# Preparation of the sorted expert-input buffers in DRAM for the mixture-of-experts stage, with the synchronisation that belonged to it

A Trainium2 kernel in raw Bass, reviewed for correctness before it was run.

## The reference

~~~python
import numpy as np
import jax
import jax.numpy as jnp
def _softmax(x, axis=-1):
    return jax.nn.softmax(x, axis=axis)
def _gelu(x):
    return jax.nn.gelu(x, approximate=True)
def _silu(x):
    return jax.nn.silu(x)
def _sigmoid(x):
    return jax.nn.sigmoid(x)
def _layernorm(x, axis=-1, eps=1e-05):
    m = jnp.mean(x, axis=axis, keepdims=True)
    v = jnp.var(x, axis=axis, keepdims=True)
    return (x - m) / jnp.sqrt(v + eps)
def _scatter_add(tgt, idx, src, axis=0):
    return tgt.at[idx].add(src)
def _segment_sum(src, seg, n):
    return jax.ops.segment_sum(src, seg, n)
kernel_name = 'mk_gps_d1_gnn_r8_08c565'
def setup_inputs(seed: int=0):
    np.random.seed(seed)
    _w = jnp.asarray
    def _rec_inputs():
        import jax
        import jax.numpy as jnp
        _gk = jax.random.key(seed)
        x = -0.0006008 + 1.001 * jax.random.normal(jax.random.fold_in(_gk, 1), (6250, 256), jnp.float32)
        src = jax.random.randint(jax.random.fold_in(_gk, 2), (100000,), 0, 6250, jnp.int32)
        dst = jax.random.randint(jax.random.fold_in(_gk, 3), (100000,), 0, 6250, jnp.int32)
        _o = jnp.argsort(dst, stable=True)
        src = src[_o]
        dst = dst[_o]
        edge_attr_64 = 5.96457e-05 + 0.999887 * jax.random.normal(jax.random.fold_in(_gk, 12), (100000, 64), jnp.float32)
        node_vec1 = jax.random.uniform(jax.random.fold_in(_gk, 13), (6250, 1), jnp.float32, 0.0, 0.999943)
        return (x, src, dst, edge_attr_64, node_vec1)
    x, src, dst, edge_attr_64, node_vec1 = _rec_inputs()
    def _L0_gnn_setup():
        import jax, jax.numpy as jnp
        import numpy as np
        N_NODES = 1250
        N_EDGES = 20000
        IN_FEATS = 256
        E_DIMS = 64
        NEG_SLOPE = 0.01
        key = jax.random.key(seed)
        ks = jax.random.split(key, 8)
        h = jax.random.normal(ks[0], (N_NODES, IN_FEATS), dtype=jnp.float32)
        w = jax.random.normal(ks[1], (N_EDGES, E_DIMS), dtype=jnp.float32)
        snorm_n = jax.random.uniform(ks[2], (N_NODES, 1), dtype=jnp.float32)
        edge_src = jax.random.randint(ks[3], (N_EDGES,), 0, N_NODES, dtype=jnp.int64)
        edge_dst = jax.random.randint(ks[4], (N_EDGES,), 0, N_NODES, dtype=jnp.int64)
        W_self = jax.random.normal(ks[5], (IN_FEATS, IN_FEATS), dtype=jnp.float32) * np.sqrt(2.0 / IN_FEATS)
        W_func = jax.random.normal(ks[6], (IN_FEATS, IN_FEATS), dtype=jnp.float32) * np.sqrt(2.0 / IN_FEATS)
        W_att = jax.random.normal(ks[7], (1, 2 * IN_FEATS + E_DIMS), dtype=jnp.float32) * np.sqrt(2.0 / (2 * IN_FEATS + E_DIMS))
        return {'h': h, 'w': w, 'snorm_n': snorm_n, 'edge_src': edge_src, 'edge_dst': edge_dst, 'W_self': W_self, 'W_func': W_func, 'W_att': W_att}
    _L0_gnn_all = _L0_gnn_setup()
    _L0_gnn_in = {k: v for k, v in _L0_gnn_all.items() if k in ('W_self', 'W_func', 'W_att')}
    del _L0_gnn_all
    def _L0_mix_setup():
        import jax, jax.numpy as jnp
        import numpy as np
        D_MODEL = 256
        NHEAD = 8
        D_HEAD = D_MODEL // NHEAD
        DIM_FF = 1024
        B, L = (4, 2048)
        LN_EPS = 1e-05
        def _layernorm(x, g, b):
            mu = jnp.mean(x, axis=-1, keepdims=True)
            var = jnp.mean((x - mu) ** 2, axis=-1, keepdims=True)
            return (x - mu) * jax.lax.rsqrt(var + LN_EPS) * g + b
        def _phi(x):
            return jnp.where(x > 0, x + 1.0, jnp.exp(x))
        key = jax.random.key(seed)
        ks = jax.random.split(key, 16)
        s_in = 1.0 / np.sqrt(D_MODEL)
        s_ff = 1.0 / np.sqrt(DIM_FF)
        inp = {'x': jax.random.normal(ks[0], (B, L, D_MODEL), dtype=jnp.float32), 'Wq': jax.random.normal(ks[1], (D_MODEL, D_MODEL), dtype=jnp.float32) * s_in, 'bq': jnp.zeros((D_MODEL,), jnp.float32), 'Wk': jax.random.normal(ks[2], (D_MODEL, D_MODEL), dtype=jnp.float32) * s_in, 'bk': jnp.zeros((D_MODEL,), jnp.float32), 'Wv': jax.random.normal(ks[3], (D_MODEL, D_MODEL), dtype=jnp.float32) * s_in, 'bv': jnp.zeros((D_MODEL,), jnp.float32), 'Wo': jax.random.normal(ks[4], (D_MODEL, D_MODEL), dtype=jnp.float32) * s_in, 'bo': jnp.zeros((D_MODEL,), jnp.float32), 'W1': jax.random.normal(ks[5], (D_MODEL, DIM_FF), dtype=jnp.float32) * s_in, 'b1': jnp.zeros((DIM_FF,), jnp.float32), 'W2': jax.random.normal(ks[6], (DIM_FF, D_MODEL), dtype=jnp.float32) * s_ff, 'b2': jnp.zeros((D_MODEL,), jnp.float32), 'ln1_g': jnp.ones((D_MODEL,), jnp.float32), 'ln1_b': jnp.zeros((D_MODEL,), jnp.float32), 'ln2_g': jnp.ones((D_MODEL,), jnp.float32), 'ln2_b': jnp.zeros((D_MODEL,), jnp.float32)}
        return inp
    _L0_mix_all = _L0_mix_setup()
    _L0_mix_in = {k: v for k, v in _L0_mix_all.items() if k in ('Wq', 'bq', 'Wk', 'bk', 'Wv', 'bv', 'Wo', 'bo', 'W1', 'b1', 'W2', 'b2', 'ln1_g', 'ln1_b', 'ln2_g', 'ln2_b')}
    del _L0_mix_all
    def _L0_ffn_setup():
        import jax, jax.numpy as jnp
        import numpy as np
        E, D, H, TOP_K = (6, 256, 256, 2)
        ROUTER_H = D // 2
        key = jax.random.key(seed)
        ks = jax.random.split(key, 12)
        s = 1.0 / np.sqrt(D)
        sh = 1.0 / np.sqrt(H)
        sr = 1.0 / np.sqrt(ROUTER_H)
        return {'features': jax.random.normal(ks[0], (8, 512, D), dtype=jnp.float32), 'router_w1': jax.random.uniform(ks[1], (D, ROUTER_H), jnp.float32, -s, s), 'router_b1': jnp.zeros((ROUTER_H,), jnp.float32), 'router_w2': jax.random.uniform(ks[2], (ROUTER_H, E), jnp.float32, -sr, sr), 'router_b2': jnp.zeros((E,), jnp.float32), 'expert_w1': jax.random.uniform(ks[3], (E, D, H), jnp.float32, -s, s), 'expert_b1': jnp.zeros((E, H), jnp.float32), 'expert_w2': jax.random.uniform(ks[4], (E, H, H), jnp.float32, -sh, sh), 'expert_b2': jnp.zeros((E, H), jnp.float32), 'expert_w3': jax.random.uniform(ks[5], (E, H, D), jnp.float32, -sh, sh), 'expert_b3': jnp.zeros((E, D), jnp.float32)}
    _L0_ffn_all = _L0_ffn_setup()
    _L0_ffn_in = {k: v for k, v in _L0_ffn_all.items() if k in ('router_w1', 'router_b1', 'router_w2', 'router_b2', 'expert_w1', 'expert_b1', 'expert_w2', 'expert_b2', 'expert_w3', 'expert_b3')}
    del _L0_ffn_all
    return {'x': x, 'src': src, 'dst': dst, 'edge_attr_64': edge_attr_64, 'node_vec1': node_vec1, 'L0_gnn_W_self': _L0_gnn_in['W_self'], 'L0_gnn_W_func': _L0_gnn_in['W_func'], 'L0_gnn_W_att': _L0_gnn_in['W_att'], 'L0_mix_Wq': _L0_mix_in['Wq'], 'L0_mix_bq': _L0_mix_in['bq'], 'L0_mix_Wk': _L0_mix_in['Wk'], 'L0_mix_bk': _L0_mix_in['bk'], 'L0_mix_Wv': _L0_mix_in['Wv'], 'L0_mix_bv': _L0_mix_in['bv'], 'L0_mix_Wo': _L0_mix_in['Wo'], 'L0_mix_bo': _L0_mix_in['bo'], 'L0_mix_W1': _L0_mix_in['W1'], 'L0_mix_b1': _L0_mix_in['b1'], 'L0_mix_W2': _L0_mix_in['W2'], 'L0_mix_b2': _L0_mix_in['b2'], 'L0_mix_ln1_g': _L0_mix_in['ln1_g'], 'L0_mix_ln1_b': _L0_mix_in['ln1_b'], 'L0_mix_ln2_g': _L0_mix_in['ln2_g'], 'L0_mix_ln2_b': _L0_mix_in['ln2_b'], 'L0_ffn_router_w1': _L0_ffn_in['router_w1'], 'L0_ffn_router_b1': _L0_ffn_in['router_b1'], 'L0_ffn_router_w2': _L0_ffn_in['router_w2'], 'L0_ffn_router_b2': _L0_ffn_in['router_b2'], 'L0_ffn_expert_w1': _L0_ffn_in['expert_w1'], 'L0_ffn_expert_b1': _L0_ffn_in['expert_b1'], 'L0_ffn_expert_w2': _L0_ffn_in['expert_w2'], 'L0_ffn_expert_b2': _L0_ffn_in['expert_b2'], 'L0_ffn_expert_w3': _L0_ffn_in['expert_w3'], 'L0_ffn_expert_b3': _L0_ffn_in['expert_b3']}
def reference(x, src, dst, edge_attr_64, node_vec1, L0_gnn_W_self, L0_gnn_W_func, L0_gnn_W_att, L0_mix_Wq, L0_mix_bq, L0_mix_Wk, L0_mix_bk, L0_mix_Wv, L0_mix_bv, L0_mix_Wo, L0_mix_bo, L0_mix_W1, L0_mix_b1, L0_mix_W2, L0_mix_b2, L0_mix_ln1_g, L0_mix_ln1_b, L0_mix_ln2_g, L0_mix_ln2_b, L0_ffn_router_w1, L0_ffn_router_b1, L0_ffn_router_w2, L0_ffn_router_b2, L0_ffn_expert_w1, L0_ffn_expert_b1, L0_ffn_expert_w2, L0_ffn_expert_b2, L0_ffn_expert_w3, L0_ffn_expert_b3):
    import jax
    import jax.numpy as jnp
    def _L0_gnn_ref(h, w, snorm_n, edge_src, edge_dst, W_self, W_func, W_att):
        import jax, jax.numpy as jnp
        import numpy as np
        N_NODES = 1250
        N_EDGES = 20000
        IN_FEATS = 256
        E_DIMS = 64
        NEG_SLOPE = 0.01
        N = h.shape[0]
        h_s = h @ W_self.T
        z = h @ W_func.T
        concat_z = jnp.concatenate([z[edge_src], z[edge_dst], w], axis=-1)
        e = jax.nn.leaky_relu(concat_z @ W_att.T, negative_slope=NEG_SLOPE)[:, 0]
        m = jax.ops.segment_max(e, edge_dst, num_segments=N)
        e_exp = jnp.exp(e - m[edge_dst])
        denom = jax.ops.segment_sum(e_exp, edge_dst, num_segments=N)
        alpha = e_exp / denom[edge_dst]
        agg = jax.ops.segment_sum(alpha[:, None] * z[edge_src], edge_dst, num_segments=N)
        h_new = h_s + agg
        deg = jax.ops.segment_sum(jnp.ones_like(e), edge_dst, num_segments=N)
        h_new = jnp.where(deg[:, None] > 0, h_new, h)
        h_new = jax.nn.relu(h_new)
        return h + h_new
    def _L0_mix_ref(x, Wq, bq, Wk, bk, Wv, bv, Wo, bo, W1, b1, W2, b2, ln1_g, ln1_b, ln2_g, ln2_b):
        import jax, jax.numpy as jnp
        import numpy as np
        D_MODEL = 256
        NHEAD = 8
        D_HEAD = D_MODEL // NHEAD
        DIM_FF = 1024
        B, L = (4, 2048)
        LN_EPS = 1e-05
        def _layernorm(x, g, b):
            mu = jnp.mean(x, axis=-1, keepdims=True)
            var = jnp.mean((x - mu) ** 2, axis=-1, keepdims=True)
            return (x - mu) * jax.lax.rsqrt(var + LN_EPS) * g + b
        def _phi(x):
            return jnp.where(x > 0, x + 1.0, jnp.exp(x))
        Bq, Lq, _ = x.shape
        q = (x @ Wq + bq).reshape(Bq, Lq, NHEAD, D_HEAD)
        k = (x @ Wk + bk).reshape(Bq, Lq, NHEAD, D_HEAD)
        v = (x @ Wv + bv).reshape(Bq, Lq, NHEAD, D_HEAD)
        q_phi = _phi(q)
        k_phi = _phi(k)
        kv = jnp.einsum('blhd,blhe->bhde', k_phi, v)
        k_sum = k_phi.sum(axis=1)
        z = 1.0 / (jnp.einsum('blhd,bhd->blh', q_phi, k_sum) + 1e-06)
        out = jnp.einsum('blhd,bhde,blh->blhe', q_phi, kv, z)
        out = out.reshape(Bq, Lq, D_MODEL) @ Wo + bo
        x = _layernorm(x + out, ln1_g, ln1_b)
        ff = jax.nn.relu(x @ W1 + b1) @ W2 + b2
        x = _layernorm(x + ff, ln2_g, ln2_b)
        return x
    def _L0_ffn_ref(features, router_w1, router_b1, router_w2, router_b2, expert_w1, expert_b1, expert_w2, expert_b2, expert_w3, expert_b3):
        import jax, jax.numpy as jnp
        import numpy as np
        E, D, H, TOP_K = (6, 256, 256, 2)
        ROUTER_H = D // 2
        rh = jax.nn.relu(features @ router_w1 + router_b1)
        expert_logits = jax.nn.softmax(rh @ router_w2 + router_b2, axis=-1)
        top_w, top_i = jax.lax.top_k(expert_logits, TOP_K)
        routing_weights = jax.nn.softmax(top_w, axis=-1)
        h1 = jax.nn.relu(jnp.einsum('bsd,edh->bseh', features, expert_w1) + expert_b1)
        h2 = jax.nn.relu(jnp.einsum('bseh,ehf->bsef', h1, expert_w2) + expert_b2)
        expert_out = jnp.einsum('bsef,efo->bseo', h2, expert_w3) + expert_b3
        sel = jnp.take_along_axis(expert_out, top_i[:, :, :, None], axis=2)
        combined = jnp.sum(sel * routing_weights[..., None], axis=2)
        return combined
    xn = _layernorm(x, axis=-1)
    x = x + _L0_gnn_ref(xn, edge_attr_64, node_vec1, src, dst, L0_gnn_W_self, L0_gnn_W_func, L0_gnn_W_att) + _L0_mix_ref(xn[None], L0_mix_Wq, L0_mix_bq, L0_mix_Wk, L0_mix_bk, L0_mix_Wv, L0_mix_bv, L0_mix_Wo, L0_mix_bo, L0_mix_W1, L0_mix_b1, L0_mix_W2, L0_mix_b2, L0_mix_ln1_g, L0_mix_ln1_b, L0_mix_ln2_g, L0_mix_ln2_b)[0]
    x = x + _L0_ffn_ref(_layernorm(x, axis=-1)[None], L0_ffn_router_w1, L0_ffn_router_b1, L0_ffn_router_w2, L0_ffn_router_b2, L0_ffn_expert_w1, L0_ffn_expert_b1, L0_ffn_expert_w2, L0_ffn_expert_b2, L0_ffn_expert_w3, L0_ffn_expert_b3)[0]
    return x
_drawn_inputs = setup_inputs
def setup_inputs(seed=0):
    import zlib
    import numpy as np
    out = dict(_drawn_inputs(seed))
    spreads = {'L0_mix_bq': (0.0, 0.8),
     'L0_mix_bk': (0.0, 0.8),
     'L0_mix_bv': (0.0, 0.1),
     'L0_mix_bo': (0.0, 0.1),
     'L0_mix_b1': (0.0, 0.402),
     'L0_mix_b2': (0.0, 0.292),
     'L0_mix_ln1_g': (1.0, 0.2),
     'L0_mix_ln1_b': (0.0, 0.1),
     'L0_mix_ln2_g': (1.0, 0.2),
     'L0_mix_ln2_b': (0.0, 0.1),
     'L0_ffn_router_b1': (0.0, 0.637),
     'L0_ffn_router_b2': (0.0, 0.421),
     'L0_ffn_expert_b1': (0.0, 0.8),
     'L0_ffn_expert_b2': (0.0, 0.8),
     'L0_ffn_expert_b3': (0.0, 0.337)}
    factors = {'L0_mix_Wq': 8.0,
     'L0_mix_Wk': 8.0,
     'L0_mix_Wv': 8.0,
     'L0_ffn_expert_w1': 3.442,
     'L0_ffn_expert_w2': 2.944}
    for name, (base, spread) in spreads.items():
        noise = np.random.default_rng([zlib.crc32(name.encode()), seed]).standard_normal(out[name].shape)
        drawn = base * np.exp(spread * noise) if base else spread * noise
        out[name] = jnp.asarray(drawn.astype(out[name].dtype))
    for name, factor in factors.items():
        out[name] = (out[name] * factor).astype(out[name].dtype)
    return out
~~~

## The kernel before

This version passed the check below.

Parts that the change does not touch are left out, as marked.

~~~python
from contextlib import ExitStack
import concourse.bass as bass
from concourse import mybir
F32 = mybir.dt.float32
I32 = mybir.dt.int32
U32 = mybir.dt.uint32
BF16 = mybir.dt.bfloat16
F32R = mybir.dt.float32r
ALU = mybir.AluOpType
ACT = mybir.ActivationFunctionType
AX = mybir.AxisListType
N, D = 6250, 256
E, ED = 100000, 64
R = 125
GROUP = 2 * R
GROUPS = N // GROUP
BLOCKS = N // R
LISTS = E // R
KEYS = 8
STEPS = 850
QS, CS = 85, 10
JH = CS // 2
LROW = CS * R
LPAD = -(-(LROW + 2) // 16) * 16
FF = 1024
FC = FF // 128
HEAD = 32
EXPERTS = 6
LO = R
HIS = BLOCKS
PART = 3
ZS = STEPS // GROUPS
HS = 3
SUBS = ((0, 17), (17, ZS))
AHEAD = ZS // 2
SLOTS = 36
TRIO = 6
RIN = [min(TRIO, ZS - TRIO * k) for k in range(-(-ZS // TRIO))]
LIN = [len([q for q in range(QS) if (q + 1) % HS == k]) for k in range(HS)]
CHUNK = 32
SPLIT = 112
ATTRS = 3
AIN = [(GROUPS + ATTRS - 1 - k) // ATTRS for k in range(ATTRS)]
ON_ACT = 8
LN = 6
CBUF = 4
ROTATION = (0, 1, 3, 4, 5, 6)
PRODUCTS = [("blocks", 0, 0), ("blocks", 0, 1)] + [(kind, g, j) for i in range(1, GROUPS + 1) for kind, g, j in
            [("func", i - 1, 0), ("func", i - 1, 1), ("kv", i - 1, 0), ("kv", i - 1, 1)]
            + ([("index", i - 8, 0)] if 8 <= i < 14 else [])] + [("spread", k, h) for k in range(PART) for h in range(2)]
SLOT = {p: n for n, p in enumerate(PRODUCTS)}
READ_BY = {"func": "scored", "kv": "p1_phi", "index": "a_done", "blocks": "spread"}
GIN = [(GROUPS + LN - 1 - k) // LN for k in range(LN)]
XB = 4
FB = 3
PB = 3
FOUT = [(GROUPS + FB - 1 - k) // FB for k in range(FB)]
TOUT = [(GROUPS + XB - 1 - k) // XB for k in range(XB)]
BIG = 1e30
EPS = 1e-5
ROUND = 12582912.0
T = 256
PARTS = (10, 9, 6)
TILES = tuple((2 * GROUP * n + EXPERTS * (T - 1)) // T for n in PARTS)
GROUP0 = tuple(sum(PARTS[:k]) for k in range(len(PARTS)))
TILE0 = tuple(sum(TILES[:k]) for k in range(len(PARTS)))
ALL_TILES = sum(TILES)
PART_OF = [k for k, n in enumerate(PARTS) for _ in range(n)]
TPART = [k for k, n in enumerate(TILES) for _ in range(n)]
FILLS = tuple(-(-T * n // (128 * (GROUPS - 1))) for n in TILES)
# ... lines 71 to 80 left out
def freed(eng, sem, count):
    if not (isinstance(count, int) and count <= 0):
        eng.wait_ge(sem, count)
def repeated(eng, n, body, first=0, peeled=1):
# ... lines 85 to 88 left out
def build(nc, x, src, dst, attr, wselfT, wfuncT, wfunc, att_nodes, att_edge, wq, wk, wv, wo, w1, w2,
          bq, b1, bkv, rowvecs, rw1, rb1, rw2, rb2, ew1, ew2, ew3, eb1, eb2, eb3, out):
    assert STEPS >= LISTS + BLOCKS - 1 and QS * CS == STEPS
    ctx = ExitStack()
    with ctx:
        def sb(name, shape, dt=F32, stack=ctx):
            return stack.enter_context(nc.sbuf_tensor(name, shape, dt))
        sems = {}
        def s(name):
            if name not in sems:
                sems[name] = ctx.enter_context(nc.semaphore(name))
            return sems[name]
        xn_rows = nc.dram_tensor("xn_rows", (N, D), F32).ap()
        xnT_d = nc.dram_tensor("xnT_d", (GROUPS, 128, 2 * GROUP), F32).ap()
        self_rows = nc.dram_tensor("self_rows", (N, D), F32).ap()
        mix_rows = nc.dram_tensor("mix_rows", (N, D), F32).ap()
        func_rows = nc.dram_tensor("func_rows", (N, D), F32).ap()
        ew_d = nc.dram_tensor("ew_d", (LISTS, R), F32).ap()
        blk_d = nc.dram_tensor("blk_d", (STEPS,), I32).ap()
        lr_d = nc.dram_tensor("lr_d", (QS, 2 * LROW), BF16).ap()
        sorted_d = [nc.dram_tensor(f"sorted_d{p}", (n * (GROUPS - 1) * 128, D), F32).ap() for p, n in enumerate(FILLS)]
        y_d = [nc.dram_tensor(f"y_d{p}", (T * n, D), F32).ap() for p, n in enumerate(TILES)]
        def rows_of(t, g):
            v = t.rearrange("(g j p) d -> g p j d", j=2, p=R)
            return v[bass.ds(g, 1)].rearrange("g p j d -> (g p) j d")
        ident = sb("ident", [128, 128])
        bmask = sb("bmask", [128, 128])
# ... lines 116 to 165 left out
        smr = spare[0:1, :].rearrange("p (k q) -> p k q", k=12)
        m_x, zrow = spare[0:R, 0:2 * D].rearrange("p (j n) -> p j n", j=2), spare[:, 2 * D:3 * D]
        m_xr = sb("m_xr", [R, 2, D])[:]
        work = sb("work", [128, 16 * 512])
        def w(k, shape, n=1):
# ... lines 171 to 174 left out
            v = v[:, 0:size]
            if len(shape) == 3:
                v = v.rearrange("p (a b) -> p a b", a=shape[1])
            return v
# ... lines 179 to 201 left out
        NB = 2 * max(PARTS)
# ... lines 203 to 230 left out
        LR0 = SLOTS * (D + 1) - HS * LPAD
        assert LR0 + LPAD >= ATTRS * CHUNK * ED and LR0 >= HS * LPAD
        lr_bc = [wexp[:, LR0 + (k + 1) % HS * LPAD:LR0 + (k + 1) % HS * LPAD + LROW].bitcast(BF16) for k in range(HS)]
        lr_oh = [wexp[:, k * LPAD:k * LPAD + LROW + 2].bitcast(BF16) for k in range(HS)]
# ... lines 235 to 263 left out
        bank = [ctx.enter_context(nc.psum_tensor(f"bank{i}", [128, 512], F32)) for i in range(8)]
# ... lines 265 to 272 left out
        def blocks_of_part(p):
            return range(2 * GROUP0[p], 2 * (GROUP0[p] + PARTS[p]))
        def after_tile(k):
            p = TPART[k]
# ... lines 277 to 279 left out
            z = k - TILE0[p]
            return [b[a] for a in range(max(0, 2 * (z - 2)), max(0, min(2 * (z - 1), len(b))))]
        def last_blocks():
            return blocks_of_part(len(PARTS) - 1)
        assert all(2 * (TILES[p] - 2) >= 2 * PARTS[p - 1] for p in range(1, len(PARTS)))
        block = ctx.enter_context(nc.Block())
        LOADS_EARLY, LOADS_MIX, LOADS_LATE, CONSTS = 7, 20, 3 * EXPERTS, 15
        @block.sync
        def _(sp):
# ... lines 289 to 307 left out
            load("w_in", attn_c[:], att_nodes)
            load("w_in", bk_r[:, 0, :], bkv[:, 0:D].to_broadcast([PART, D]))
            load("w_in", awe[:], att_edge.to_broadcast([R, ED]))
            load("w_in", wfuncT_s[:, :, 0:D], cols(wfuncT))
            attr_in(0)
# ... lines 313 to 326 left out
            def third_in(q):
                freed(sp, s("lr_oh"), q - HS + 1)
                load(f"third_in{(q + 1) % HS}", lr_bc[q % HS], lr_d[q:q + 1].to_broadcast([128, 2 * LROW]))
            for g in range(GROUPS):
                sp.wait_ge(s("normed"), g + 1)
# ... lines 332 to 355 left out
            third_in(HS + 2)
            load("w2_in", w2_s[:], cols(w2))
            third_in(HS + 3)
            load("w2_in", bv_bc[:], bkv[:, D:2 * D].to_broadcast([128, D]))
            load("w2_in", bq_c[:], bq)
            third_in(HS + 4)
            load("w2_in", b1_c[:], b1)
            load("w2_in", rb2_bc[:], rb2.to_broadcast([R, EXPERTS]))
            load("w2_in", rb1_c[:], rb1)
            third_in(HS + 5)
            for k in range(6):
                load("w2_in", rv[:, k, :], rowvecs[k:k + 1, :].to_broadcast([R, D]))
                third_in(HS + 6 + k)
            load("w2_in", eb_c[:, 0], eb1)
            load("w2_in", eb_c[:, 1], eb2)
            third_in(HS + 12)
            load("w2_in", wself_s[:], cols(wselfT))
            third_in(HS + 13)
            load("w2_in", rw1_s[:], cols(rw1))
            load("w2_in", rw2_s[:], rw2)
            for q in range(HS + 14, QS):
                third_in(q)
            for k in range(XB):
                sp.wait_ge(s(f"tiles_out{k}"), 16 * TOUT[k])
            def mix_in(g):
                freed(sp, s("l_self_ps"), g)
                load("m_xnT", xnT_in.rearrange("p c n -> p (c n)"),
                     xnT_d[bass.ds(g, 1)].rearrange("g p n -> (g p) n"))
                freed(sp, s("m_xb"), g)
                load_rows("m_xn", xn_in, rows_of(xn_rows, g))
            def self_out(g):
                sp.wait_ge(s("l_self"), g + 1)
                load_rows("self_out", rows_of(self_rows, g), l_self)
            def mix_out(g):
                sp.wait_ge(s("m_out"), g + 1)
                load_rows("m_stored", rows_of(mix_rows, g), m_o)
            def whole_in(g):
                freed(sp, s("m_out"), g)
                load_rows("m_whole", m_x, rows_of(x, g))
                load_rows("m_whole", m_xr, rows_of(xn_rows, g))
            fill_v = [t.rearrange("(g a p) d -> g p a d", a=FILLS[p], p=128) for p, t in enumerate(sorted_d)]
            mix_in(0)
            def body(i):
                mix_in(i + 1)
                self_out(i)
                if not (isinstance(i, int) and i == 0):
                    mix_out(i - 1)
                whole_in(i)
                if isinstance(i, int) and i == 0:
                    sp.wait_ge(s("zrow"), 1)
                for p, n in enumerate(FILLS):
                    load("filled", fill_v[p][bass.ds(i, 1)].rearrange("g p a d -> (g p) a d"),
                         zrow[:, None, :].to_broadcast([128, n, D]))
            repeated(sp, GROUPS - 1, body)
            self_out(GROUPS - 1)
            mix_out(GROUPS - 2)
            whole_in(GROUPS - 1)
            def group_in(g):
                freed(sp, s("c_t"), g - CBUF + 1)
                freed(sp, s("c_x1"), g - CBUF + 1)
                for to, rows in ((c_self, self_rows), (c_xn, xn_rows), (c_x2, mix_rows)):
                    load_rows(f"group_in{g % CBUF}", to[g % CBUF], rows_of(rows, g))
            sp.wait_ge(s("m_q"), GROUPS)
            sp.wait_ge(s("m_xb"), GROUPS)
            sp.wait_ge(s("m_o_ps"), GROUPS)
            sp.wait_ge(s("self_out"), 32 * GROUPS)
            sp.wait_ge(s("m_stored"), 32 * GROUPS)
            group_in(0)
            group_in(1)
            sp.wait_ge(s("stepped"), STEPS)
            sp.wait_ge(s("summed"), STEPS)
            group_in(2)
            group_in(3)
            mix_out(GROUPS - 1)
            load("b3_in", b3_bc.rearrange("p e n -> p (e n)"), eb3.rearrange("e n -> (e n)")[None, :].to_broadcast([128, EXPERTS * D]))
            for g in range(4, GROUPS):
                if g == GROUPS - 1:
                    sp.wait_ge(s("m_stored"), 32 * (GROUPS + 1))
                group_in(g)
                for n in range(2 * (g - 4), min(2 * (g - 3), LOADS_LATE)):
                    load("wexp_in", wexpv[:, n // EXPERTS, n % EXPERTS], cols((ew1, ew2, ew3)[n // EXPERTS][n % EXPERTS]))
            def tile_in(k):
                p = TPART[k]
                if k == TILE0[p]:
                    sp.wait_ge(s(f"sent{p}"), 16 * 4 * PARTS[p])
                freed(sp, s("g_T"), k - 2)
                z = k - TILE0[p]
                load(f"third_in{k % 3}", g_x[k % 3], sorted_d[p][T * z:T * (z + 1)].rearrange("(j p) d -> p j d", p=128))
            def tile_out(k):
                sp.wait_ge(s("g_y"), k + 1)
                load(f"tiles_out{k % 2}",
                     y_d[TPART[k]][T * (k - TILE0[TPART[k]]):T * (k - TILE0[TPART[k]] + 1)]
                     .rearrange("(j p) d -> p j d", p=128), g_y[k % 2])
            def block_out(b):
                sp.wait_ge(s("o_sum"), b + 1)
                load_rows(f"rows_out{4 + b % 2}", out[R * b:R * (b + 1)], o_out[b % 2])
            sp.wait_ge(s("filled"), 16 * len(PARTS) * (GROUPS - 1))
            sp.wait_ge(s("c_t"), GROUPS)
            for k in range(5):
                tile_in(k)
            for k in range(ALL_TILES):
                if k + 5 < ALL_TILES:
                    tile_in(k + 5)
                tile_out(k)
                for b in after_tile(k):
                    block_out(b)
            for b in last_blocks():
                block_out(b)
            for k in range(2):
                sp.wait_ge(s(f"rows_out{4 + k}"), 32 * (GIN[4 + k] + BLOCKS // 2))
        @block.gpsimd
        def _(pool):
            own = Own(pool, s("pool_own"), 0, 0)
            iota = dict(allow_small_or_imprecise_dtypes=True)
            pool.iota(iota_k[:], [[1, KEYS]], base=0, channel_multiplier=KEYS, **iota).then_inc(s("consts"), 1)
            pool.iota(iota_n, [[1, STEPS]], base=0, channel_multiplier=0, **iota).then_inc(s("consts"), 1)
            pool.iota(iota_s[:], [[1, CS]], base=0, channel_multiplier=CS, **iota).then_inc(s("consts"), 1)
            pool.memset(ones_p[:], 1.0).then_inc(s("consts"), 1)
            pool.memset(ones_row[:], 1.0).then_inc(s("consts"), 1)
            pool.iota(iota_t[:], [[1, 32]], base=0, channel_multiplier=0, **iota).then_inc(s("consts"), 1)
            own.did(pool.memset(ident[:], 0.0))
            own.did(pool.memset(bmask[:], 1.0))
            own.settle()
            pool.affine_select(out=ident[:], in_=ident[:], compare_op=ALU.not_equal, fill=1.0, base=0,
                               pattern=[[-1, 128]], channel_multiplier=1).then_inc(s("consts"), 1)
            bm = bmask[:].rearrange("p (b k) -> p b k", k=HEAD)
            own.did(pool.affine_select(out=bm, in_=bm, compare_op=ALU.is_ge, fill=0.0, base=0,
                                       pattern=[[-HEAD, 128 // HEAD], [0, HEAD]], channel_multiplier=1))
            own.settle()
            pool.affine_select(out=bm, in_=bm, compare_op=ALU.is_ge, fill=0.0, base=HEAD - 1,
                               pattern=[[HEAD, 128 // HEAD], [0, HEAD]],
                               channel_multiplier=-1).then_inc(s("consts"), 1)
            pool.iota(iota_r[:], [[1, R]], base=0, channel_multiplier=0, **iota).then_inc(s("consts"), 1)
            pool.iota(iota_e[:], [[1, EXPERTS]], base=0, channel_multiplier=0, **iota).then_inc(s("consts"), 1)
            pool.memset(ones[:], 1.0).then_inc(s("consts"), 1)
            pool.memset(zeros, 0.0).then_inc(s("consts"), 1)
            pool.memset(eps_c[:], EPS).then_inc(s("consts"), 1)
# ... lines 493 to 495 left out
            for c in range(CS):
                at = bass.IndirectOffsetOnAxis(ap=tab_i[:, 0, c:c + 1], axis=0)
                for d_, s_ in ((src_i, src), (dst_i, dst)):
                    pool.indirect_dma_start(d_[:, c * R:(c + 1) * R], None,
                                            s_.rearrange("(t e) -> t e", e=R), at).then_inc(s("sd_in"), 16)
            pool.wait_ge(s("a_done"), 6)
            def away_of(p):
                freed(pool, s("masked"), 3 * (p - HS + 1))
                pool.tensor_tensor(
                    away[:, p % HS, :].rearrange("p (j n) -> p j n", n=HIS),
                    iota_h[:, None, :].to_broadcast([R, CS, HIS]),
                    a_hi[:, p:p + 1, :].rearrange("p a j -> p j a").to_broadcast([R, CS, HIS]),
                    ALU.subtract).then_inc(s("away"), 1)
            pool.wait_ge(s("turned"), GROUPS)
            for k in range(LN):
                pool.wait_ge(s(f"rows_out{k}"), 32 * GIN[k])
            for p in range(HS):
                away_of(p)
            pool.wait_ge(s("small_out"), 48)
            pool.wait_ge(s("lr_done"), 1)
            for c in range(CS):
                pool.indirect_dma_start(ew_l[:, c * R:(c + 1) * R], None, ew_d,
                                        bass.IndirectOffsetOnAxis(ap=tab_i[:, 0, c:c + 1], axis=0)
                                        ).then_inc(s("ew_in"), 16)
            for p in range(HS, QS):
                away_of(p)
            pool.wait_ge(s("lr_used"), QS)
            for k in range(FB):
                pool.wait_ge(s(f"f_out{k}"), 32 * FOUT[k])
            pool.memset(ring[:, :, D:D + 1], 1.0).then_inc(s("ring_ones"), 1)
            pool.wait_ge(s("ring_ones"), 1)
            def step_rows(n):
                z = n % ZS
                freed(pool, s("stepped"), n - ZS + 1)
                pool.indirect_dma_start(ring[:, z, 0:D], None, func_rows,
                                        bass.IndirectOffsetOnAxis(ap=a_src[:, n // CS, n % CS:n % CS + 1], axis=0)
                                        ).then_inc(s(f"rows_in{z // TRIO}"), 16)
            for n in range(STEPS):
                step_rows(n)
            def send(p):
                pool.wait_ge(s("filled"), 16 * len(PARTS) * (GROUPS - 1))
                pool.wait_ge(s("slots"), p + 1)
                pool.wait_ge(s("normed"), GROUPS + 2 * (GROUP0[p] + PARTS[p]))
                for b in blocks_of_part(p):
                    for k in range(2):
                        pool.indirect_dma_start(sorted_d[p], bass.IndirectOffsetOnAxis(ap=rt_i[:, b, k:k + 1], axis=0),
                                                accv[:, b, 0:D], None).then_inc(s(f"sent{p}"), 16)
            def back(p):
                done = TILE0[p] + TILES[p]
                for k in range(2):
                    pool.wait_ge(s(f"tiles_out{k}"), 16 * (TOUT[k] + (done + 1 - k) // 2))
                for b in blocks_of_part(p):
                    freed(pool, s("o_sum"), b - 3)
                    for k in range(2):
                        pool.indirect_dma_start(o_in[b % 4][:, k], None, y_d[p],
                                                bass.IndirectOffsetOnAxis(ap=rt_i[:, b, k:k + 1], axis=0)
                                                ).then_inc(s(f"rows_in{b % 4}"), 16)
            for p in range(len(PARTS)):
                send(p)
            for p in range(len(PARTS)):
                back(p)
        @block.tensor
        def _(pe):
            def mm(o, l, r, first, last_, **kw):
                return pe.matmul(o, l, r, start=first, stop=last_, **kw)
            pe.wait_ge(s("tab_v"), 1)
            pe.wait_ge(s("consts"), 4)
            for c in range(CS):
                for k in range(KEYS):
                    last = mm(bank[1][0:QS, c:c + 1], below[:, k, c::CS], ones_p[0:LISTS // KEYS, 0:1], k == 0, k == KEYS - 1)
            last.then_inc(s("tab_ps"), 1)
            pe.wait_ge(s("w_in"), 16 * LOADS_EARLY)
            for c in range(2):
                for o in range(2):
                    last = mm(bank[0][:, 2 * c:2 * c + 2], wfunc_s[:, o, c * 128:(c + 1) * 128],
                              attn_c[:, o, :], o == 0, o == 1)
            last.then_inc(s("tab_ps"), 1)
            pe.wait_ge(s("tab_v"), 2)
            pe.wait_ge(s("consts"), 4)
            pe.wait_ge(s("tab_v"), 4)
            pe.wait_ge(s("consts"), CONSTS)
            def its_bank(kind, g, j):
                return bank[ROTATION[SLOT[kind, g, j] % len(ROTATION)]]
            def bank_read(kind, g, j):
                n = SLOT[kind, g, j] - len(ROTATION)
                if n >= 0:
                    was, g0, j0 = PRODUCTS[n]
# ... lines 583 to 658 left out
            def body(i, rows=HS):
                for h in range(rows):
# ... lines 661 to 667 left out
                    for j in range(CS):
                        last = mm(bank[2 + 2 * h][:, PART * j:PART * (j + 1)],
                                  lr_oh[h][0:R, LROW + j * R:LROW + j * R + 128],
                                  s2_p[:, bass.ds(q + j * QS, 1), :].rearrange("p a k -> p (a k)"), True, True)
                    last.then_inc(s("lr_used"), 1)
            repeated(pe, QS // HS, body)
# ... lines 674 to 721 left out
            def down(g, j, h):
                if h == 0:
                    pe.wait_ge(s("m_hread"), g * 8 + 8)
                if j == 0 and h == 0:
                    freed(pe, s("m_z2"), g)
                for f in range(h * FC // 2, (h + 1) * FC // 2):
# ... lines 728 to 827 left out
            def ranks(p):
                n = 2 * PARTS[p] * EXPERTS
                pe.wait_ge(s("r_dve"), 3 * p + 3)
                pe.wait_ge(s("have"), 2)
# ... lines 832 to 835 left out
            for i in range(GROUPS + 4):
# ... lines 837 to 842 left out
                if 0 <= i - 4 < GROUPS:
                    logits(i - 4)
                for p in range(len(PARTS)):
                    if i == GROUP0[p] + PARTS[p] + 4 - (p == len(PARTS) - 1):
                        ranks(p)
            experts = {}
            def choose(k):
                p = TPART[k]
                if k not in experts:
# ... lines 852 to 856 left out
                    for a in range(n):
                        experts[k + a] = values[a]
                return bass.ds(experts[k], 1)
            def tile_turn(k):
                pe.wait_ge(s(f"third_in{k % 3}"), 16 * (2 * AIN[k % 3] + LIN[k % 3] + k // 3 + 1))
# ... lines 862 to 908 left out
        def _(act):
# ... lines 910 to 927 left out
            def func_copy(g, j):
                act.wait_ge(s("func"), 2 * g + j + 1)
                if j == 0:
                    freed(act, s(f"f_out{g % FB}"), 32 * (g // FB))
                act.activation(f_s[g % FB][:, j], bank[ROTATION[SLOT["func", g, j] % len(ROTATION)]][0:R, 0:D],
                               ACT.Copy).then_inc(s("f_done"), 1)
                act.activation(sc[:, :, 2 * g + j], bank[ROTATION[SLOT["func", g, j] % len(ROTATION)]][0:R, D:D + 2],
                               ACT.Copy).then_inc(s("scored"), 1)
            def func_out(g):
# ... lines 937 to 939 left out
            def kv_parts(g, j):
                act.wait_ge(s("p1_kv"), 2 * g + j + 1)
                kv = bank[ROTATION[SLOT["kv", g, j] % len(ROTATION)]][0:R, :]
                freed(act, s("p1_phi"), 2 * (g - 1) + j + 1)
                act.activation(p_exp[:, j], kv[:, 0:D], ACT.Exp).then_inc(s("p1_exp"), 1)
# ... lines 945 to 967 left out
            for k in range(PART):
                for h in range(2):
                    act.activation(s2_p[:, h * JH * QS:(h + 1) * JH * QS, k],
                                   bank[ROTATION[SLOT["spread", k, h] % len(ROTATION)]][0:R, 0:JH * QS],
                                   ACT.Copy).then_inc(s("s2_spread"), 1)
            def sel_sums(i, rows=HS):
# ... lines 974 to 1026 left out
            def clear(a, b):
                return act.activation(acc[:, a:b], zeros[0:R, 0:1].to_broadcast([R, b - a]), ACT.Copy).then_inc(s("soft_in"), 1)
            clear(0, 2 * (LROW + 4))
            m_norm(0)
# ... lines 1031 to 1061 left out
            def route_exp(p):
                n = 2 * PARTS[p]
                act.wait_ge(s("r_dve"), 3 * p + 1)
                act.activation(r_pr[:, 0:n * EXPERTS], r_pr[:, 0:n * EXPERTS], ACT.Exp).then_inc(s("r_act"), 1)
                act.wait_ge(s("r_dve"), 3 * p + 2)
                act.activation(rx[:, 4, 0:n], rx[:, 3, 0:n], ACT.Exp).then_inc(s("r_act"), 1)
            for i in range(GROUPS + 4):
# ... lines 1069 to 1074 left out
                if 0 <= i - 3 < GROUPS:
                    router_relu(i - 3)
                for p in range(len(PARTS)):
                    if i == GROUP0[p] + PARTS[p] + 4 - (p == len(PARTS) - 1):
                        route_exp(p)
            act.wait_ge(s("ln"), 3 * GROUPS)
# ... lines 1081 to 1102 left out
            def act_expert(k):
                p = TPART[k]
                if k not in chosen:
# ... lines 1106 to 1110 left out
                    for a in range(n):
                        chosen[k + a] = values[a]
                return bass.ds(chosen[k], 1)
            for i in range(-3, ALL_TILES):
                if i + 3 < ALL_TILES:
# ... lines 1116 to 1121 left out
        def _(v):
# ... lines 1123 to 1191 left out
            def p1_edges(c):
                h = c % ATTRS
                v.wait_ge(s(f"third_in{h}"), 32 * (c // ATTRS + 1))
                v.tensor_tensor(attr_s[:, h], attr_s[:, h], awe[:, None, :].to_broadcast([R, CHUNK, ED]),
                                ALU.mult).then_inc(s("attr_mul"), 1)
                v.wait_ge(s("attr_mul"), c + 1)
                v.tensor_reduce(ew_n[:, c * CHUNK:(c + 1) * CHUNK], attr_s[:, c % ATTRS], AX.X,
                                ALU.add).then_inc(s("attr_used"), 1)
            def kv_phi(g):
                for j in range(2):
                    v.wait_ge(s("p1_exp"), 4 * g + 2 * j + 2)
                    freed(v, s("p1_sum"), 2 * (g - PB) + j + 1)
                    v.scalar_tensor_tensor(p_phi[g % PB][:, j], p_exp[:, j], 1.0, bank[ROTATION[SLOT["kv", g, j] % len(ROTATION)]][0:R, 0:D], ALU.min,
                                           ALU.add).then_inc(s("p1_phi"), 1)
            def index_rows():
# ... lines 1207 to 1224 left out
            def index_columns(a):
# ... lines 1226 to 1228 left out
                v.tensor_copy(to[:, :, j0:j0 + JH].rearrange("p q j -> p j q"),
                              bank[ROTATION[SLOT["index", a, 0] % len(ROTATION)]][0:R, 0:JH * QS].rearrange("p (j q) -> p j q", q=QS)).then_inc(s("a_done"), 1)
            def segment_starts():
                t.did(v.memset(reset[:, 0:1], 0.0))
# ... lines 1233 to 1330 left out
            def blocks_of(n, count):
                _, values = nc.values_load_multi_w_load_instructions(
                    blk_row[:, bass.ds(n, count)], engines=[mybir.EngineType.DVE], min_val=0, max_val=BLOCKS - 1,
                    skip_runtime_bounds_check_because="tab_i is clamped to BLOCKS - 1 and counts up from 0")
                return values
            def spread_of(own, z, st_, j):
# ... lines 1337 to 1344 left out
            def by_row(z, to, k, op):
                return v.tensor_tensor(to, z, rv[:, k:k + 1, :].to_broadcast([R, 2, D]), op)
            def m_clip(g):
                v.wait_ge(s("m_q"), g + 1)
# ... lines 1349 to 1469 left out
            v.tensor_copy(sm[:, 1:2], b_l[:, 0:1]).then_inc(s("summary"), 1)
            v.tensor_tensor(sm[:, 2:3], dst_f[:, 0:1], dst_f[:, LROW - 1:LROW], ALU.is_equal).then_inc(s("summary"), 1)
            v.tensor_copy(sm[:, 3:4], dst_f[:, 0:1]).then_inc(s("summary"), 1)
            v.tensor_copy(sm[:, 4:5], dst_f[:, LROW - 1:LROW]).then_inc(s("summary"), 1)
            m_attention(0)
            m_biased(0)
            v.wait_ge(s("soft_ps"), 2)
            x_.did(v.tensor_copy(smr[:, 0:5, 0:QS], bank[3][0:1, 0:5 * QS].rearrange("p (k q) -> p k q", q=QS)))
            x_.did(v.memset(smr[:, 5:7, 0:QS], -BIG))
            x_.settle()
            row = lambda k, a, b: smr[:, k, a:b]
            x_.did(v.tensor_tensor(row(7, 1, QS), row(3, 1, QS), row(4, 0, QS - 1), ALU.is_equal))
            x_.settle()
            x_.did(v.tensor_scalar(row(8, 1, QS), row(7, 1, QS), BIG, -BIG, ALU.mult, ALU.add))
            x_.did(v.tensor_tensor(row(9, 1, QS), row(7, 1, QS), row(2, 0, QS - 1), ALU.mult))
            x_.did(v.tensor_tensor(row(10, 1, QS), row(7, 1, QS), row(2, 1, QS), ALU.mult))
            x_.settle()
            x_.did(v.tensor_scalar(row(9, 1, QS), row(9, 1, QS), BIG, -BIG, ALU.mult, ALU.add))
            x_.did(v.tensor_scalar(row(10, 1, QS), row(10, 1, QS), BIG, -BIG, ALU.mult, ALU.add))
            x_.did(v.tensor_tensor(row(0, 0, QS - 1), row(0, 0, QS - 1), row(8, 1, QS), ALU.add))
            x_.did(v.tensor_tensor(row(1, 1, QS), row(1, 1, QS), row(8, 1, QS), ALU.add))
            x_.settle()
            x_.did(v.tensor_tensor_scan(row(5, 1, QS), row(9, 1, QS), row(0, 0, QS - 1), -BIG, ALU.add, ALU.max))
            v.tensor_tensor_scan(smr[:, 6, QS - 2::-1], smr[:, 10, QS - 1:0:-1], smr[:, 1, QS - 1:0:-1], -BIG,
                                 ALU.add, ALU.max).then_inc(s("soft_v"), 1)
            v.wait_ge(s("soft_ps"), 3)
            x_.did(v.tensor_copy(sm[:, 5:7], bank[4][0:QS, 0:2]))
            x_.settle()
            scans(sm[:, 5:6], sm[:, 6:7])
            v.tensor_tensor(e_l, e_l, b_l, ALU.subtract).then_inc(s("soft_v"), 1)
            m_residual(0)
            v.wait_ge(s("p_exp"), 1)
            v.tensor_tensor(t_l, t_l, valid, ALU.mult).then_inc(s("soft_v"), 1)
            m_affine(0)
            m_keep(0)
            v.wait_ge(s("soft_ps"), 4)
            for a in range(2):
                x_.did(v.tensor_copy(a_p[:, :, JH * a:JH * a + JH].rearrange("p q j -> p j q"),
                                     bank[5 + a][0:R, 0:JH * QS].rearrange("p (j q) -> p j q", q=QS)))
            v.memset(mark[:], 0.0).then_inc(s("soft_v"), 1)
            v.memset(zrow, 0.0).then_inc(s("zrow"), 1)
            x_.settle()
            def flat(a):
                return a[:].rearrange("p q c -> p (q c)")
            def one_hot(i, z):
                at = lambda a: flat(a)[:, bass.ds(i * ZS + z, 1)]
                v.tensor_scalar(onehot[:, z % AHEAD, :], iota_r[:], at(a_rel), at(a_p), ALU.is_equal, ALU.mult).then_inc(s("onehot"), 1)
            def sub(i, h):
                z0, z1 = SUBS[h]
                return dict(zip(range(z0, z1), blocks_of(i * ZS + z0, z1 - z0)))
            def steps(i, at, z0, z1):
                for z in range(z0, z1):
                    n = i * ZS + z
                    v.wait_ge(s("stepped"), n + 1)
                    freed(v, s("summed"), n)
                    to = accv[:, bass.ds(at[z], 1), :].rearrange("p b n -> p (b n)")
                    v.tensor_tensor(to, bank[3 + z % 2][0:R, 0:D + 1], to, ALU.add).then_inc(s("summed"), 1)
                    if z + AHEAD < ZS:
                        one_hot(i, z + AHEAD)
                    elif not (isinstance(i, int) and i == GROUPS - 1):
                        one_hot(i + 1, z + AHEAD - ZS)
            def body(i, more=True):
                was = not (isinstance(i, int) and i == 0)
                at = sub(i, 0)
                steps(i, at, 0, 2)
                if was:
                    old = second_half(i - 1)
                    m_scaled2(i - 1, old, 0)
                    m_scaled2(i - 1, old, 1)
                steps(i, at, 2, 3)
                if more:
                    m_clip(i + 1)
                steps(i, at, 3, 4)
                if was:
                    m_gained2(old)
                steps(i, at, 4, 5)
                if more:
                    m_sum(i + 1)
                steps(i, at, 5, 6)
                if was:
                    m_normed2(i - 1, old)
# ... lines 1551 to 1664 left out
            def keep_logits(g):
# ... lines 1666 to 1668 left out
                v.tensor_tensor(lg_b[:, 2 * g:2 * g + 2, :],
                                bank[3 + 4 * (g % 2)][0:R, 256:272].rearrange("p (j n) -> p j n", j=2)[:, :, 0:EXPERTS],
                                rb2_bc[:, None, :].to_broadcast([R, 2, EXPERTS]), ALU.add).then_inc(s("c_lg"), 1)
            def route(p):
                b0, n = 2 * GROUP0[p], 2 * PARTS[p]
                wide = lambda a: a[:, 0:n * EXPERTS].rearrange("p (b k) -> p b k", k=EXPERTS)
                along = lambda a: a[:, 0:n, None].to_broadcast([R, n, EXPERTS])
                each = lambda a: a[:, None, :].to_broadcast([R, n, EXPERTS])
                lg, pr, m = lg_b[:, b0:b0 + n, :], wide(r_pr), wide(r_m)
                row = lambda k: rx[:, k, 0:n]
                v.wait_ge(s("c_lg"), GROUP0[p] + PARTS[p])
                o.did(v.tensor_reduce(row(0), lg, AX.X, ALU.max))
                o.settle()
# ... lines 1682 to 1752 left out
            for i in range(GROUPS + 4):
# ... lines 1754 to 1757 left out
                if 0 <= i - 4 < GROUPS:
                    keep_logits(i - 4)
                for p in range(len(PARTS)):
                    if i == GROUP0[p] + PARTS[p] + 4 - (p == len(PARTS) - 1):
                        route(p)
            picked = {}
            def picked_expert(k):
                p = TPART[k]
                if k not in picked:
# ... lines 1767 to 1770 left out
                    for a in range(n):
                        picked[k + a] = values[a]
                return bass.ds(picked[k], 1)
            v.wait_ge(s("b3_in"), 16)
            def tile_rows(k):
                v.wait_ge(s("g_o"), k + 1)
                freed(v, s(f"tiles_out{k % 2}"), 16 * (TOUT[k % 2] + k // 2))
                v.tensor_tensor(g_y[k % 2], ph(6 + k % 2), b3_bc[:, picked_expert(k), :].to_broadcast([128, 2, D]),
                                ALU.add).then_inc(s("g_y"), 1)
            def combine(b):
# ... lines 1781 to 1809 left out
_INS = ["x", "src", "dst", "attr", "wselfT", "wfuncT", "wfunc", "att_nodes", "att_edge", "wq", "wk", "wv", "wo",
# ... lines 1811 to 1830 left out
def kernel(**inputs):
# ... lines 1832 to 1835 left out
    args = [nc.dram_tensor(f"in_{n}", arrays[n].shape, mybir.dt.from_np(arrays[n].dtype), kind="ExternalInput").ap()
            for n in _INS]
    out = nc.dram_tensor("out_0", (N, D), F32, kind="ExternalOutput").ap()
# ... lines 1839 to 1842 left out
~~~

## The change

The change takes the zero-filling of `sorted_d` out of the mixer loop. About 22 MB of stores go with it, along with the `zrow` memset and the waits on `filled` and `zrow`. Routing scatters each token's row into the slot it owns, and the way back gathers only those slots from `y_d`, so the padding slots need no defined contents. The sync queue then has only the mixer's own traffic in that loop.

~~~diff
--- before.py
+++ after.py
@@ -392,21 +392,15 @@
             def whole_in(g):
                 freed(sp, s("m_out"), g)
                 load_rows("m_whole", m_x, rows_of(x, g))
                 load_rows("m_whole", m_xr, rows_of(xn_rows, g))
-            fill_v = [t.rearrange("(g a p) d -> g p a d", a=FILLS[p], p=128) for p, t in enumerate(sorted_d)]
             mix_in(0)
             def body(i):
                 mix_in(i + 1)
                 self_out(i)
                 if not (isinstance(i, int) and i == 0):
                     mix_out(i - 1)
                 whole_in(i)
-                if isinstance(i, int) and i == 0:
-                    sp.wait_ge(s("zrow"), 1)
-                for p, n in enumerate(FILLS):
-                    load("filled", fill_v[p][bass.ds(i, 1)].rearrange("g p a d -> (g p) a d"),
-                         zrow[:, None, :].to_broadcast([128, n, D]))
             repeated(sp, GROUPS - 1, body)
             self_out(GROUPS - 1)
             mix_out(GROUPS - 2)
             whole_in(GROUPS - 1)
@@ -448,9 +442,8 @@
                      .rearrange("(j p) d -> p j d", p=128), g_y[k % 2])
             def block_out(b):
                 sp.wait_ge(s("o_sum"), b + 1)
                 load_rows(f"rows_out{4 + b % 2}", out[R * b:R * (b + 1)], o_out[b % 2])
-            sp.wait_ge(s("filled"), 16 * len(PARTS) * (GROUPS - 1))
             sp.wait_ge(s("c_t"), GROUPS)
             for k in range(5):
                 tile_in(k)
             for k in range(ALL_TILES):
@@ -532,9 +525,8 @@
                                         ).then_inc(s(f"rows_in{z // TRIO}"), 16)
             for n in range(STEPS):
                 step_rows(n)
             def send(p):
-                pool.wait_ge(s("filled"), 16 * len(PARTS) * (GROUPS - 1))
                 pool.wait_ge(s("slots"), p + 1)
                 pool.wait_ge(s("normed"), GROUPS + 2 * (GROUP0[p] + PARTS[p]))
                 for b in blocks_of_part(p):
                     for k in range(2):
@@ -1506,9 +1498,8 @@
             for a in range(2):
                 x_.did(v.tensor_copy(a_p[:, :, JH * a:JH * a + JH].rearrange("p q j -> p j q"),
                                      bank[5 + a][0:R, 0:JH * QS].rearrange("p (j q) -> p j q", q=QS)))
             v.memset(mark[:], 0.0).then_inc(s("soft_v"), 1)
-            v.memset(zrow, 0.0).then_inc(s("zrow"), 1)
             x_.settle()
             def flat(a):
                 return a[:].rearrange("p q c -> p (q c)")
             def one_hot(i, z):
~~~

## The check

The check is the build for the chip, then a run in the instruction-level simulator with its race detector on. The run must end, and the outputs must be finite and agree with the reference within bounds. The ways it can end:

A. it passes
B. a data race: two accesses to the same memory (SBUF, PSUM or DRAM) that nothing orders, a PSUM bank conflict among them
C. a semaphore race: a wait that different increments can meet, or an increment or clear that is not ordered with a wait and can change what the wait sees
D. deadlock or hang: instructions wait on each other for ever, whether the build finds the cycle, the simulator stops, or the run times out
E. NaN or inf turns up in an output or on the way
F. wrong values: finite, but they differ from the reference by more than the check allows
G. a read of memory that was never written or still holds another tile's data, or an access out of bounds
H. the build refuses the kernel: no space, an operand or instruction that the hardware rules do not allow, or a check of the builder such as low-precision accumulation
I. the chip stops the program with an error

## The review, before the run

**Contents of `sorted_d` (highest risk).** Before the change, two things wrote these DRAM tensors: the zero fill and the scatters in `send`. Only the scatters remain.

Each part scatters `2 * PARTS[p]` blocks, two choices each, `R = 125` rows at a time. That is 5000, 4500 and 3000 rows for `PARTS = (10, 9, 6)`.

The reader is `tile_in`: `sorted_d[p][T * z:T * (z + 1)]`, always 256 whole rows, for every `k in range(ALL_TILES)`. `TILES` is `(500n + 1530) // 256`, which gives 25, 23 and 17. So 6400, 5888 and 4352 rows are read.

The tiles therefore read 16640 rows, of which at most 12500 are ever written. At least 4140 rows are loaded without a writer: 1400, 1388 and 1352 per part. This does not depend on the routing. Uneven expert counts only decide where the gaps lie: in the last tile of an expert, or in whole unused tiles. No shown line masks rows or skips a tile.

The simulator gives such memory NaN, so `g_x[k % 3]` receives NaN rows.

**Where the NaN goes.** The rows are token-major, and `tile_turn` has to turn them before the expert products. Its body is left out. If the turn is evaluated as a product with `ident`, it sums over the token partitions. NaN times 0 is NaN, so one padding row spoils every real token in its 128-row chunk. Those tokens are gathered by `back` and end in `out`.

If the turn is a pure move, NaN stays in its own token. It still passes through the expert products and the `tile_rows` add into `g_y`, and is stored to `y_d`. `back` gathers only the `rt_i` slots, so the final output could then stay finite. In that case only a check of intermediate values would catch it. The argument that padding is never gathered protects the output only in this second case.

**Ordering without `filled`.** The fill and the scatter wrote the same rows, and that wait in `send` ordered them. With the fill gone there is no such conflict. `send` still waits on `slots` and `normed` for `rt_i` and `accv`. `tile_in` still waits on `sent{p}` at `16 * 4 * PARTS[p]`: 2n blocks times 2 DMAs times 16 is 64n, which matches.

**Ordering without `zrow`.** `zrow` shares `spare` with `m_x` and `smr`. In trip 0, `mix_in(1)`, `self_out(0)` and `whole_in(0)` were already issued before the removed wait, so their ordering is unchanged. From trip 1, `mix_out(i - 1)` waits on `m_out`, and `whole_in(i)` has `freed(sp, s("m_out"), g)`. The late `group_in` loads keep their waits on `m_q`, `m_xb`, `m_o_ps`, `self_out` and `m_stored`. The visible code needs no other edge from the memset.

**Semaphore counts.** `filled` and `zrow` were dedicated names. Every visible increment and wait on them is removed together, so none of the visible waits is orphaned. Counts of `m_whole`, `m_stored`, `self_out`, `third_in*` and `tiles_out*` are unchanged. `x_.settle()` still follows the DVE copies tracked with `x_.did`.

**Shapes, space and build.** `FILLS` still sizes `sorted_d` at 9216, 6144 and 6144 rows, all at least the rows read. The unused `zrow` view costs nothing. No operand form changes.

**Numerics of real rows.** Slot assignment, weights and biases are untouched. Finite wrong values would need stale finite data in DRAM, which a fresh run does not supply.

The place that deserves the least trust is the full-tile load in `tile_in`, together with the turn that follows it. The remaining doubt is whether the fault is reported as an uninitialised read or as NaN. Since the simulator marks unwritten memory by filling it with NaN, the NaN itself is the likelier symptom.

A 0.17, B 0.02, C 0.01, D 0.02, E 0.51, F 0.02, G 0.24, H 0.005, I 0.005

Forecast: E

## The result

The version produced NaN or inf.

~~~text
NonfiniteError: sorted_d0 has 58112 nan elements, 88.671875%
~~~

## Why

The deleted loop was the only writer of the padding rows in `sorted_d`. Its lines were `for p, n in enumerate(FILLS):` and `load("filled", fill_v[p][bass.ds(i, 1)].rearrange("g p a d -> (g p) a d"),`, with `zrow` as the source. After the change only the indirect DMAs in `send` write these tensors, one row per token and choice.

The reader did not shrink with the writers. `tile_in` still loads `sorted_d[p][T * z:T * (z + 1)]`, 256 whole rows, for every tile.

For part 0, `PARTS[0] = 10` gives 20 blocks, two choices and 125 rows, so 5000 scattered rows. `TILES[0]` is (5000 + 1530) // 256 = 25 tiles, which is 6400 rows. At least 1400 rows of `sorted_d0` are therefore read and never written, whatever the routing. Parts 1 and 2 have at least 1388 and 1352 such rows.

The tool's numbers fit one such load exactly:

- 58112 / 0.88671875 = 65536 elements, which is 256 rows of D = 256, the window of one `tile_in` load. The whole tensor has 9216 × 256 = 2359296 elements, so the report is not about the whole tensor.
- 58112 / 256 = 227 rows. The NaN comes in whole rows, as it must when each scatter writes a whole row. The other 29 rows of that tile hold data.

A tile with 29 real rows and 227 empty ones looks like an expert's last, partly used tile. `TILES` allows up to `T - 1` spare rows per expert, which points to experts being padded to whole tiles. The lines that assign slots are left out, so this part is inference.

The message names `sorted_d0`, not `g_x` or `out`. With the size of the window, this places the report at the DRAM side of the tile load. The way the NaN would have travelled through the turn and the experts played no part.

No repair is shown. The smallest one the evidence supports is to put the fill back as it stood, which restores the version that passed the check. No lesser repair was run. Its parts are not interchangeable:

- `fill_v` and the `load("filled", ...)` loop remove the fault, because every row that a tile reads then has a writer.
- `v.memset(zrow, 0.0).then_inc(s("zrow"), 1)` and the wait on `zrow` go with it: without the memset the fill would copy whatever `zrow` held, and without the wait nothing shown would order the two.
- The wait on `filled` in `send` keeps a late zero from landing on a scattered row.
- The wait on `filled` before `sp.wait_ge(s("c_t"), GROUPS)` looks redundant for order. `tile_in` waits on `sent{p}`, whose DMAs are issued after the wait in `send`. Leaving it out is not run.

The waits did not cause the failure. Restoring the waits on `filled` without the fill would leave them with no increment to meet.

A fill of only the rows the tiles read (6400, 5888 and 4352 instead of 9216, 6144 and 6144) should also do, not run.

The fill makes the padding rows finite, so it gives those reads defined data and does not merely quiet the check. The evidence does not settle whether the NaN would have reached `out`, since the body of `tile_turn` is left out. It also does not say which tile was flagged.

## On a chip

Nothing shown settles it: no page or run shown says what these DRAM rows hold on a chip when nothing has written them, and it need not be NaN. By the code, `back` gathers only the rows named by `rt_i`, so harm to `out` would need non-finite leftovers and a step that mixes rows, such as the turn, and the lines of the turn and of the expert products are left out. If every left-out step keeps rows apart, the rubbish would be computed and dropped.

## The review in hindsight

The forecast was right. The step that decided it was to count rows read against rows written: "The tiles therefore read 16640 rows, of which at most 12500 are ever written", with the note that this does not depend on the routing. It also took the argument that padding is never gathered and saw that it protects the output only if the turn moves rows without mixing them.

One part was less exact. The section "Where the NaN goes" follows the NaN through the turn and the expert products, and makes a finite or non-finite `out` hang on the left-out turn. The run needed none of that: it reported the source tensor, in a window the size of one tile load. The sentence "only a check of intermediate values would catch it" described the kind of check that spoke, but only as a side case.

## What to carry to other kernels

When a fill or memset is removed because the padding is never used, compare the rows that are loaded with the rows that are written, not with the rows that are used at the end. A load of whole fixed-size tiles reads the padding too, and a check on intermediate data can report it before any gather can drop it. When a tool gives a count and a percentage, divide them: the size of the window and the number of whole rows can point to the load at fault.
